# A change to a kernel

A Trainium2 kernel in Tile for eight cores. Each change is traced through the code before it is run; then its result is given, and at the end why.

## The inputs

From the reference program:

~~~python
kernel_name = 'mk_flamingo_gated_d1_seqx_r8_996d9e'
~~~

The reference program's inputs, by name, type and shape, before any split over the cores:

~~~text
x: bfloat16 [64, 128, 128]
ctx_768: bfloat16 [64, 120, 96]
g_xattn: bfloat16 [1]
g_ffn: bfloat16 [1]
L0_xattn_Wq: bfloat16 [128, 128]
L0_xattn_bq: bfloat16 [128]
L0_xattn_Wk: bfloat16 [96, 128]
L0_xattn_bk: bfloat16 [128]
L0_xattn_Wv: bfloat16 [96, 128]
L0_xattn_bv: bfloat16 [128]
L0_xattn_Wo: bfloat16 [128, 128]
L0_xattn_bo: bfloat16 [128]
L0_ffn_n1_w: bfloat16 [128]
L0_ffn_n2_w: bfloat16 [128]
L0_ffn_wq: bfloat16 [128, 128]
L0_ffn_wk: bfloat16 [128, 128]
L0_ffn_wv: bfloat16 [128, 128]
L0_ffn_wo: bfloat16 [128, 128]
L0_ffn_qn_w: bfloat16 [8]
L0_ffn_kn_w: bfloat16 [8]
L0_ffn_gate_w: bfloat16 [4, 128]
L0_ffn_e0_up: bfloat16 [256, 128]
L0_ffn_e0_down: bfloat16 [128, 256]
L0_ffn_e1_w1: bfloat16 [256, 128]
L0_ffn_e1_w2: bfloat16 [256, 128]
L0_ffn_e1_down: bfloat16 [128, 256]
L0_ffn_e2_l1: bfloat16 [256, 128]
L0_ffn_e2_l2: bfloat16 [256, 256]
L0_ffn_e2_l3: bfloat16 [256, 256]
L0_ffn_e2_l4: bfloat16 [128, 256]
L0_ffn_e3_down: bfloat16 [128, 128]
L0_ffn_e3_up: bfloat16 [256, 128]
L0_ffn_e3_out: bfloat16 [128, 256]
~~~

## The kernel

This version passes the check below.

~~~python
import numpy as np
import ml_dtypes
import concourse.tile as tile
from concourse import bass, mybir
AF = mybir.ActivationFunctionType
ALU = mybir.AluOpType
AX = mybir.AxisListType
BF = mybir.dt.bfloat16
F32 = mybir.dt.float32
FH = mybir.dt.float16
CORES = ("core_a", "core_b", "hbm")
NB = 8
GB = 2
NG = NB // GB
T = 128
C = 128
SK = 120
CC = 96
H = 16
HD = 8
SCALE = HD ** -0.5
LN_EPS = 1e-5
RMS_EPS = 1.1920929e-07
BIG = 1e30
HUGE = 3.3895313892515355e38
def input_shard_spec():
    return {"x": (CORES, None, None), "ctx_768": (CORES, None, None)}
def const_tables():
    p = np.arange(128)
    eye = np.eye(128)
    e16 = (p[:, None] // 8 == np.arange(16)[None, :]).astype(np.float64)
    selw = np.zeros((128, 240))
    selw[:, 112:128] = e16
    selT = np.zeros((128, 8, 128))
    for b in range(8):
        selT[16 * b + p // 8, b, p] = 1.0
    cm = np.zeros((128, 4, 64))
    q = np.arange(64)
    cm[0:64] = (p[0:64, None] <= q[None, :])[:, None]
    on1 = np.zeros((128, 56))
    on1[:, 24:32] = 1.0
    on2 = np.zeros((128, 48))
    on2[0:64, 16:24] = 1.0
    on2[64:128, 24:32] = 1.0
    bf = lambda a: a.reshape(128, -1).astype(ml_dtypes.bfloat16)
    mask = (((p // 8) % 4)[:, None] == np.arange(4)[None, :]).astype(np.float32)
    rep = np.zeros((128, 128))
    rep[p % 8, p] = 1.0
    return {
        "f32": np.concatenate([mask, np.full((128, 4), -0.5, np.float32), np.full((128, 16), -1.0, np.float32),
                               np.stack([-(p % 2.0), np.ones(128)], axis=1).astype(np.float32)], axis=1),
        "fp16": eye.astype(np.float16),
        "eye": np.concatenate([bf(eye), bf(on1)], axis=1),
        "late": np.concatenate([bf(selw), bf(cm), bf(rep), bf(on2)], axis=1),
        "selT": bf(selT),
    }
def kernel(tc, ins, outs):
    nc = tc.nc
    out = outs[0]
    W = {k[3:]: v for k, v in ins.items() if k.startswith("L0_")}
    with (
        tc.sbuf_pool(name="const", bufs=1) as cst,
        tc.sbuf_pool(name="work", bufs=4) as wk,
        tc.sbuf_pool(name="prob", bufs=6) as pp,
        tc.psum_pool(name="pv", bufs=1) as ppv,
        tc.psum_pool(name="mm", bufs=3) as pmm,
    ):
        tab = {k: (nc.inline_tensor(v, name="tab_" + k), v.shape) for k, v in const_tables().items()}
        xs = cst.tile([T, NB, C], BF, name="xs")
        ys = cst.tile([SK, NB, CC], BF, name="ys")
        def load(eng, name, src, shape, dt):
            t = cst.tile(shape, dt, name=name)
            eng.dma_start(out=t[:], in_=src)
            return t
        def ctab(eng, k, dt):
            return load(eng, "k_" + k, tab[k][0][:, :], list(tab[k][1]), dt)
        def xload(g, eng):
            s = slice(g * GB, (g + 1) * GB)
            eng.dma_start(out=xs[:, s, :], in_=ins["x"][s].rearrange("b t c -> t b c"))
        def yload(g, eng):
            s = slice(g * GB, (g + 1) * GB)
            eng.dma_start(out=ys[:, s, :], in_=ins["ctx_768"][s].rearrange("b t c -> t b c"))
        def col(name, n=128, eng=None):
            return load(eng or nc.sync, "c_" + name, W[name][:].unsqueeze(1), [n, 1], BF)
        sy, po = nc.sync, nc.gpsimd
        def part(t, src, eng, a, b):
            eng.dma_start(out=t[:, a:b, :], in_=src[a:b].rearrange("b t c -> t b c"))
        x_in, y_in = ins["x"], ins["ctx_768"]
        part(xs, x_in, sy, 0, 2)
        part(ys, y_in, nc.scalar, 0, 2)
        eye = ctab(sy, "eye", BF)
        ident, on1 = eye[:, 0:128], eye[:, 128:184]
        kf = ctab(nc.scalar, "f32", F32)
        mask, pw4, pw1 = kf[:, 0:4], kf[:, 4:8], kf[:, 8:24]
        wx = {}
        for n, r, e in (("Wk", CC, sy), ("Wv", CC, po), ("Wq", C, po)):
            wx[n] = load(e, "x" + n, W["xattn_" + n][:, :], [r, 128], BF)
        identh = ctab(sy, "fp16", FH)
        bk_b = col("xattn_bk")
        bq_b = col("xattn_bq")
        nc.scalar.preload_act_table_set("natural_log_exp_and_others")
        part(xs, x_in, sy, 2, 8)
        part(ys, y_in, sy, 2, 8)
        gts = cst.tile([128, 2], BF, name="gts")
        po.dma_start(out=gts[:, 0:1], in_=ins["g_xattn"][:].partition_broadcast(128))
        po.dma_start(out=gts[:, 1:2], in_=ins["g_ffn"][:].partition_broadcast(128))
        wx["Wo"] = load(sy, "xWo", W["xattn_Wo"][:, :], [C, 128], BF)
        bv_b = col("xattn_bv")
        bo_r = load(sy, "bo_r", W["xattn_bo"][:].partition_broadcast(2), [2, 128], BF)
        wn = {}
        def wload(n, rows, cols, eng):
            blk = max(1, rows // 128)
            p = min(rows, 128)
            wn[n] = load(eng, "n_" + n, W["ffn_" + n].rearrange("(k p) c -> p k c", p=p), [p, blk, cols], BF)
        n1_b = col("ffn_n1_w")
        for n in ("wq", "wk", "wv", "wo"):
            wload(n, 128, 128, sy)
        late = ctab(sy, "late", BF)
        selw, cmask, rep, on2 = late[:, 0:240], late[:, 240:496], late[:, 496:624], late[:, 624:672]
        qkn = cst.tile([8, 2], BF, name="qkn")
        for j, n in enumerate(("ffn_qn_w", "ffn_kn_w")):
            sy.dma_start(out=qkn[:, j:j + 1], in_=W[n][:].unsqueeze(1))
        selT_t = ctab(sy, "selT", BF)
        selT = selT_t[:].rearrange("p (b a) -> p b a", b=8)
        n2row = load(sy, "n2row", W["ffn_n2_w"][:].partition_broadcast(128), [128, 128], BF)
        wload("gate_w", 4, 128, sy)
        for n in ("e2_l1", "e3_up", "e0_up", "e1_w1", "e1_w2"):
            wload(n, 256, 128, sy)
        wload("e2_l2", 256, 256, sy)
        wload("e2_l3", 256, 256, sy)
        wload("e3_down", 128, 128, sy)
        for n in ("e0_down", "e1_down", "e2_l4", "e3_out"):
            wload(n, 128, 256, sy)
        warm = cst.tile([128, 512], BF, name="warm")
        nc.vector.memset(warm[:], 0.0)
        ones1 = cst.tile([2, 128], BF, name="ones1")
        nc.vector.memset(ones1[:], 1.0)
        pv2 = ppv.tile([128, 2, 2, T], F32, name="pv")
        def heat(n):
            for _ in range(n):
                nc.tensor.matmul(pv2[:], lhsT=warm[:, 0:128], rhs=warm[:], start=True, stop=True)
        cb = cst.tile([128, 4], F32, name="cb")
        for i, v in enumerate((LN_EPS, 0.0, RMS_EPS)):
            nc.vector.memset(cb[:, i:i + 1], v)
        vx = cst.tile([SK, 24 + NB * H * 32], FH, name="vx")
        vs = cst.tile([128, 24 + NB * H * 32], FH, name="vs")
        vz = cst.tile([128, 16 + NB * 8 * 32], FH, name="vz")
        def zero(t, margin, n, G):
            a = 0 if G == 0 else margin + G * GB * n * 32
            b = margin + (G + 1) * GB * n * 32
            nc.gpsimd.memset(t[:, a:b].bitcast(F32), 0.0)
        def blocks(t, margin, G, n, off, parts=slice(0, 128)):
            a = margin + G * GB * n * 32
            return t[parts, a:a + GB * n * 32].rearrange("p (n e) -> p n e", e=32)[:, :, off:off + 8]
        zero(vx, 24, H, 0)
        def fcol(src, name, parts=128):
            t = cst.tile([parts, 1], F32, name=name)
            nc.gpsimd.tensor_copy(t[:], src)
            return t
        bkc, bqc = fcol(bk_b[:], "bkc"), fcol(bq_b[:], "bqc")
        n1c = fcol(n1_b[:], "n1c")
        for G in range(1, NG):
            zero(vx, 24, H, G)
        for G in range(NG):
            zero(vs, 24, H, G)
            zero(vz, 16, 8, G)
        tg = cst.tile([128, 2], F32, name="tg")
        wT = {}
        wo_s = wx["Wo"]
        brow = cst.tile([2, 128], BF, name="brow")
        wqk = cst.tile([128, 1], F32, name="wqk")
        yT = cst.tile([CC, NB, SK], BF, name="yT")
        kTx = cst.tile([128, NB, SK], FH, name="kTx")
        x1 = cst.tile([T, NB, C], F32, name="x1")
        mvx = cst.tile([T, NB, 2], F32, name="mvx")
        rsx = cst.tile([T, NB], F32, name="rsx")
        def grp(G):
            return slice(G * GB, (G + 1) * GB)
        def trans(dst, src, kparts):
            idn = identh if src.dtype == FH else ident
            nc.tensor.transpose(dst, src, idn[0:kparts, 0:kparts])
        def heads8(ap):
            return ap.rearrange("p b (h d) -> p (b h) d", d=8)
        def bn(dst, src):
            st = wk.tile([T, 6], F32, name="st")
            nc.vector.bn_stats(st[:], src)
            nc.vector.bn_aggr(dst, st[:])
        def rsqrt_act(dst, src, bias, scale=1.0):
            nc.scalar.activation(dst, src, AF.Ln, scale=scale, bias=cb[:, bias:bias + 1])
            nc.scalar.activation(dst, dst, AF.Exp, scale=-0.5)
        def masked(src):
            dst = wk.tile([128, GB, 4, T], FH, name="qbd")
            for j in range(4):
                nc.vector.tensor_scalar(dst[:, :, j, :], src, mask[:, j:j + 1], None, op0=ALU.mult)
            return dst
        qx, aTx, sop, aTs, mop = {}, {}, {}, {}, {}
        def x_stats(bs):
            for b in bs:
                bn(mvx[:, b, :], xs[:, b, :])
            yield
            rsqrt_act(rsx[:, bs[0]:bs[-1] + 1], mvx[:, bs[0]:bs[-1] + 1, 1], 0)
            yield
        def cross_pre(G):
            gs, bs = grp(G), range(G * GB, (G + 1) * GB)
            ps = pmm.tile([128, GB, 128], BF, name="mm")
            for i, b in enumerate(bs):
                trans(ps[0:CC, i, 0:SK], ys[:, b, :], SK)
            if G == 0:
                for _ in x_stats([0, 1]):
                    pass
            yield
            nc.vector.tensor_copy(yT[:, gs, :], ps[0:CC, :, 0:SK])
            xn = wk.tile([T, GB, C], FH, name="xn")
            for i, b in enumerate(bs):
                nc.vector.tensor_scalar(xn[:, i, :], xs[:, b, :], mvx[:, b, 0:1], rsx[:, b:b + 1],
                                        op0=ALU.subtract, op1=ALU.mult)
            yield 1
            ps = pmm.tile([128, GB, 128], FH, name="mm")
            for i in range(GB):
                trans(ps[:, i, :], xn[:, i, :], 128)
            yield 1
            xnT = wk.tile([C, GB, T], FH, name="xnT")
            nc.vector.tensor_copy(xnT[:], ps[:])
            kv = pmm.tile([128, 512], F32, name="mm")
            nc.tensor.matmul(kv[:, 0:GB * SK], lhsT=wx["Wk"][:], rhs=yT[:, gs, :], start=True, stop=True)
            for i, b in enumerate(bs):
                nc.tensor.matmul(kv[0:SK, 256 + 128 * i:384 + 128 * i], lhsT=yT[:, b, :], rhs=wx["Wv"][:],
                                 start=True, stop=True)
            yield 1
            nc.scalar.activation(kTx[:, gs, :], kv[:, 0:GB * SK].rearrange("p (b k) -> p b k", b=GB),
                                 AF.Identity, bias=bkc[:])
            nc.vector.tensor_copy(blocks(vx, 24, G, H, 0, slice(0, SK)),
                                  kv[0:SK, 256:512].rearrange("p (h d) -> p h d", d=8))
            ps = pmm.tile([128, GB, 128], F32, name="mm")
            nc.tensor.matmul(ps[:], lhsT=wx["Wq"][:], rhs=xnT[:], start=True, stop=True)
            yield
            qT = wk.tile([128, GB, T], FH, name="qT")
            nc.scalar.activation(qT[:], ps[:], AF.Identity, bias=bqc[:])
            yield
            qx[G] = masked(qT[:])
        def cross_S(G, i, s):
            for g in range(4):
                r = slice(32 * g, 32 * g + 32)
                nc.tensor.matmul(s[g // 2][0:SK, g % 2, :], lhsT=kTx[r, G * GB + i, :], rhs=qx[G][r, i, :, :],
                                 start=True, stop=True, tile_position=(32 * g, 0))
        def cross_PV(G, i, pv, sm, P):
            for dst, ones in ((pv, False), (sm, True)):
                for j in range(4):
                    for g in range(4):
                        p = 24 + ((G * GB + i) * H + 4 * g + j) * 32 - 8 * j
                        lhsT = on1[0:SK, 24 - 8 * j:56 - 8 * j] if ones else vx[0:SK, p:p + 32]
                        nc.tensor.matmul(dst[32 * g:32 * g + 32, :], lhsT=lhsT,
                                         rhs=P[g // 2][0:SK, g % 2, j * 128:(j + 1) * 128],
                                         start=(j == 0), stop=(j == 3), tile_position=(0, 32 * g),
                                         skip_group_check=True)
        def self_S(G, i, s):
            qbd, kn = sop[G][0:2]
            mm = nc.tensor.matmul
            for g in range(4):
                r = slice(32 * g, 32 * g + 32)
                mm(s[g // 2][:, g % 2, 0:256], lhsT=kn[r, i, :], rhs=qbd[r, i, :, 64:128], start=True, stop=True,
                   tile_position=(32 * g, 0), skip_group_check=True)
            for t in range(2):
                for g in range(4):
                    r = slice(32 * g, 32 * g + 32)
                    mm(s[g // 2][64 * t:64 * t + 64, g % 2, 256:384], lhsT=kn[r, i, 0:64],
                       rhs=qbd[r, i, t::2, 0:64], start=True, stop=True, tile_position=(32 * g, 64 * t),
                       skip_group_check=True)
        def self_mask(p):
            hi = p[64:128, :, 0:384].rearrange("p g (a q) -> p g a q", q=64)
            nc.gpsimd.affine_select(hi, hi, pattern=[[0, 2], [0, 6], [1, 64]], base=0, channel_multiplier=-1,
                                    compare_op=ALU.is_ge, fill=0.0)
            lo = p[0:64, :, 256:384]
            nc.vector.tensor_tensor(lo, lo, cmask[0:64].rearrange("p (g q) -> p g q", g=2), op=ALU.mult)
        def self_PV(G, i, pv, sm, P):
            b = G * GB + i
            mm = nc.tensor.matmul
            for dst, ones in ((pv, False), (sm, True)):
                for j in range(4):
                    for g in range(4):
                        p = 24 + (b * H + 4 * g + j) * 32 - 8 * j
                        lhsT = on1[:, 24 - 8 * j:56 - 8 * j] if ones else vs[:, p:p + 32]
                        mm(dst[32 * g:32 * g + 32, 64:128], lhsT=lhsT,
                           rhs=P[g // 2][:, g % 2, j * 64:(j + 1) * 64],
                           start=(j == 0), stop=(j == 3), tile_position=(0, 32 * g), skip_group_check=True)
                for c in range(2):
                    for g in range(4):
                        p = 16 + (b * 8 + 2 * g + c) * 32 - 16 * c
                        lhsT = on2[:, 16 - 16 * c:48 - 16 * c] if ones else vz[:, p:p + 32]
                        mm(dst[32 * g:32 * g + 32, 0:64], lhsT=lhsT,
                           rhs=P[g // 2][:, g % 2, 256 + 64 * c:320 + 64 * c],
                           start=(c == 0), stop=(c == 1), tile_position=(0, 32 * g), skip_group_check=True)
        def norm(slot, dst, scale=None):
            rec = wk.tile([128, T], F32, name="rec")
            nc.scalar.activation(rec[:], pv2[:, slot, 1], AF.Ln)
            nc.scalar.activation(rec[:], rec[:], AF.Exp, scale=-1.0)
            yield
            if scale is not None:
                nc.vector.scalar_tensor_tensor(dst, pv2[:, slot, 0], scale, rec[:], op0=ALU.mult, op1=ALU.mult)
            else:
                nc.vector.tensor_tensor(dst, pv2[:, slot, 0], rec[:], op=ALU.mult)
        def wtrans(n, scale=None, zero=False, dt=BF):
            src = wn[n]
            p, blk, cols = src.shape[0], src.shape[1], src.shape[2]
            kb = cols // 128
            t = cst.tile([128, kb, blk * p], dt, name="t_" + n)
            if zero:
                nc.gpsimd.memset(t[:, :, 0:32], 0.0)
            ps = pmm.tile([128, kb, blk * p], BF, name="mm")
            for k in range(kb):
                for b in range(blk):
                    trans(ps[:, k, b * p:(b + 1) * p], src[:, b, k * 128:(k + 1) * 128], p)
            yield
            if scale is not None:
                nc.vector.tensor_scalar(t[:], ps[:], scale, None, op0=ALU.mult)
            elif zero:
                nc.vector.tensor_copy(t[:, :, 32:], ps[:, :, 32:])
            else:
                nc.vector.tensor_copy(t[:], ps[:])
            wT[n] = t
            yield 1
        def consts():
            tge = cst.tile([128, 2], F32, name="tge")
            nc.scalar.activation(tge[:], gts[:], AF.Exp, scale=2.0)
            yield 1
            nc.vector.tensor_scalar(tge[:], tge[:], 1.0, None, op0=ALU.add)
            nc.vector.reciprocal(tg[:], tge[:])
            nc.vector.tensor_scalar(tg[:], tg[:], -2.0, 1.0, op0=ALU.mult, op1=ALU.add)
            ps = pmm.tile([128, 512], F32, name="mm")
            nc.tensor.matmul(ps[0:2, 0:128], lhsT=bv_b[:].to_broadcast([C, 2]), rhs=wo_s[:], start=True, stop=True)
            yield
            bsum = cst.tile([2, 128], F32, name="bsum")
            nc.vector.tensor_tensor(bsum[:], bo_r[:], ps[0:2, 0:128], op=ALU.add)
            nc.vector.tensor_scalar(bsum[:], bsum[:], tg[0:2, 0:1], None, op0=ALU.mult)
            bhi = cst.tile([2, 128], BF, name="bhi")
            nc.vector.tensor_copy(bhi[:], bsum[:])
            nc.vector.scalar_tensor_tensor(bsum[:], bhi[:], kf[0:2, 24:25], bsum[:], op0=ALU.mult, op1=ALU.add)
            nc.vector.tensor_scalar(brow[:], bsum[:], kf[0:2, 25:26], None, op0=ALU.mult)
            yield 1
            for n in ("wq", "wk", "wv"):
                yield from wtrans(n, scale=n1c[:], dt=FH)
            yield from wtrans("wo", zero=True)
            ps = pmm.tile([128, 512], F32, name="mm")
            nc.tensor.matmul(ps[:, 0:2], lhsT=rep[0:8, :], rhs=qkn[:], start=True, stop=True)
            yield
            qkw = cst.tile([128, 2], F32, name="qkw")
            nc.vector.tensor_copy(qkw[:], ps[:, 0:2])
            nc.vector.tensor_tensor(wqk[:], qkw[:, 0:1], qkw[:, 1:2], op=ALU.mult)
        def moe_weights(names):
            for n in names:
                yield from wtrans(n, zero=n in ("e0_down", "e1_down", "e3_out", "e2_l4"))
        def chain_a(G):
            gs, bs = grp(G), range(G * GB, (G + 1) * GB)
            aT = aTx[G]
            ps = pmm.tile([T, GB, C], F32, name="mm")
            nc.tensor.matmul(ps[:], lhsT=ident, rhs=xs[:, gs, :], start=True, stop=False)
            nc.tensor.matmul(ps[:], lhsT=ones1[:], rhs=brow[:].unsqueeze(1).to_broadcast([2, GB, 128]),
                             start=False, stop=False)
            for i in range(GB):
                nc.tensor.matmul(ps[:, i, :], lhsT=aT[:, i, :], rhs=wo_s[:], start=False, stop=(i == GB - 1))
            yield
            nc.scalar.copy(x1[:, gs, :], ps[:])
            yield
            mv = wk.tile([T, GB, 2], F32, name="mv")
            for i, b in enumerate(bs):
                bn(mv[:, i, :], x1[:, b, :])
            rv = wk.tile([T, 2, GB], F32, name="rv")
            nc.vector.tensor_scalar(rv[:, 0], mv[:, :, 1], LN_EPS, None, op0=ALU.add)
            nc.vector.tensor_scalar(rv[:, 1], mv[:, :, 1], 1.0 + RMS_EPS, RMS_EPS * LN_EPS,
                                    op0=ALU.mult, op1=ALU.add)
            yield
            rsqrt_act(rv[:], rv[:], 1)
            yield
            hh = wk.tile([T, GB, C], FH, name="hh")
            for i, b in enumerate(bs):
                nc.vector.tensor_scalar(hh[:, i, :], x1[:, b, :], mv[:, i, 0:1], rv[:, 1, i:i + 1],
                                        op0=ALU.subtract, op1=ALU.mult)
            z = wk.tile([T, GB, C], F32, name="z")
            for i, b in enumerate(bs):
                nc.gpsimd.tensor_scalar(z[:, i, :], x1[:, b, :], mv[:, i, 0:1], rv[:, 0, i:i + 1],
                                        op0=ALU.subtract, op1=ALU.mult)
            yield 1
            ps = pmm.tile([128, GB, 128], FH, name="mm")
            for i in range(GB):
                trans(ps[:, i, :], hh[:, i, :], 128)
            yield
            hT = wk.tile([C, GB, T], FH, name="hT")
            nc.vector.tensor_copy(hT[:], ps[:])
            yield 1
            ps = pmm.tile([128, 2, GB, T], F32, name="mm")
            for a, n in enumerate(("wq", "wk")):
                nc.tensor.matmul(ps[:, a], lhsT=wT[n][:, 0, :], rhs=hT[:], start=True, stop=True)
            yield 1
            raw = wk.tile([128, 2, GB, T], FH, name="raw")
            nc.scalar.copy(raw[:], ps[:])
            ps = pmm.tile([128, 2, GB, 128], F32, name="mm")
            for i in range(GB):
                nc.tensor.matmul(ps[:, 0, i, :], lhsT=hT[:, i, :], rhs=wT["wv"][:, 0, :], start=True, stop=True)
            for i in range(GB):
                nc.tensor.matmul(ps[64:128, 1, i, :], lhsT=hT[:, i, 0:64], rhs=wT["wv"][:, 0, :],
                                 start=True, stop=True, tile_position=(0, 64))
            yield
            sq = wk.tile([128, 2, GB, T], FH, name="sq")
            nc.vector.tensor_tensor(sq[:], raw[:], raw[:], op=ALU.mult)
            nc.vector.tensor_copy(blocks(vs, 24, G, H, 0), heads8(ps[:, 0]))
            nc.gpsimd.tensor_copy(
                blocks(vz, 16, G, 8, 0, slice(0, 64)),
                blocks(vs, 24, G, H, 0, slice(0, 64)).rearrange("p (c t) d -> p c t d", t=2)[:, :, 0, :])
            nc.vector.tensor_copy(
                blocks(vz, 16, G, 8, 8, slice(64, 128)),
                ps[64:128, 1].rearrange("p b (c t d) -> p (b c) t d", t=2, d=8)[:, :, 1, :])
            yield
            ps = pmm.tile([128, T], F32, name="mm")
            n = 2 * GB
            for k in range(n):
                nc.tensor.matmul(ps[:], lhsT=selw[:, 112 - 16 * k:240 - 16 * k], rhs=sq[:, k // GB, k % GB, :],
                                 start=(k == 0), stop=(k == n - 1))
            yield
            rs = wk.tile([128, T], F32, name="rs")
            nc.scalar.activation(rs[:], ps[:], AF.Ln, scale=1.0 / HD, bias=cb[:, 2:3])
            rsb = wk.tile([128, T], FH, name="rsb")
            nc.scalar.activation(rsb[:], rs[:], AF.Exp, scale=-0.5)
            yield 1
            ps = pmm.tile([128, 2, GB, T], F32, name="mm")
            for k in range(n):
                nc.tensor.matmul(ps[:, k // GB, k % GB, :], lhsT=selT[:, k, :], rhs=rsb[:], start=True, stop=True)
            yield
            qn = wk.tile([128, GB, T], FH, name="qT")
            nc.vector.tensor_tensor(qn[:], raw[:, 0], ps[:, 0], op=ALU.mult)
            kn = wk.tile([128, GB, T], FH, name="kn")
            nc.vector.scalar_tensor_tensor(kn[:], raw[:, 1], wqk[:, 0:1], ps[:, 1], op0=ALU.mult, op1=ALU.mult)
            yield
            sop[G] = (masked(qn[:]), kn, z)
        def chain_b(G):
            gs, z, aT = grp(G), sop[G][2], aTs[G]
            ps = pmm.tile([T, GB, C], F32, name="mm")
            for i in range(GB):
                nc.tensor.matmul(ps[:, i, :], lhsT=aT[:, i, :], rhs=wT["wo"][:, 0, :], start=True, stop=True)
            yield
            x2 = wk.tile([T, GB, C], F32, name="x2")
            nc.vector.tensor_tensor(x2[:], z[:], ps[:], op=ALU.add)
            mv = wk.tile([T, GB, 2], F32, name="mv2")
            for i in range(GB):
                bn(mv[:, i, :], x2[:, i, :])
            ms = wk.tile([T, GB], F32, name="ms")
            nc.vector.tensor_tensor(ms[:], mv[:, :, 0], mv[:, :, 0], op=ALU.mult)
            nc.vector.tensor_tensor(ms[:], ms[:], mv[:, :, 1], op=ALU.add)
            yield
            r3 = wk.tile([T, GB], F32, name="r3")
            if G < NG - 2:
                rsqrt_act(r3[:], ms[:], 2)
            else:
                nc.gpsimd.tensor_scalar(r3[:], ms[:], RMS_EPS, None, op0=ALU.add)
                nc.gpsimd.tensor_tensor(r3[:], r3[:], pw4[:, 0:GB], op=ALU.pow)
            yield
            xf = wk.tile([T, GB, C], FH, name="xf")
            for i in range(GB):
                nc.vector.scalar_tensor_tensor(xf[:, i, :], x2[:, i, :], r3[:, i:i + 1], n2row[:],
                                               op0=ALU.mult, op1=ALU.mult)
            base = wk.tile([T, GB, C], F32, name="base")
            nc.gpsimd.tensor_scalar(base[:], x2[:], tg[:, 1:2], None, op0=ALU.mult)
            nc.gpsimd.tensor_tensor(base[:], base[:], x1[:, gs, :], op=ALU.add)
            yield 1
            ps = pmm.tile([128, GB, 128], FH, name="mm")
            for i in range(GB):
                trans(ps[:, i, :], xf[:, i, :], 128)
            yield
            xfT = wk.tile([C, GB, T], FH, name="xfT")
            nc.vector.tensor_copy(xfT[:], ps[:])
            mop[G] = [xfT, base]
            if G % 2:
                yield 1
                yield from gates(G // 2)
        gw = {}
        def gates(Q):
            gp, n4 = nc.vector, 2 * GB
            ps = pmm.tile([T, n4, 4], F32, name="mm")
            for i in range(n4):
                nc.tensor.matmul(ps[:, i, :], lhsT=mop[2 * Q + i // GB][0][:, i % GB, :],
                                 rhs=wT["gate_w"][:, 0, :], start=True, stop=True)
            yield
            t4 = lambda nm: wk.tile([T, n4, 4], F32, name=nm)
            bc4 = lambda a: a.unsqueeze(2).to_broadcast([T, n4, 4])
            lg = t4("lg")
            gp.tensor_scalar(lg[:], ps[:], -HUGE, HUGE, op0=ALU.max, op1=ALU.min)
            mx = wk.tile([T, n4], F32, name="mx")
            gp.tensor_reduce(mx[:], lg[:], axis=AX.X, op=ALU.max)
            d = t4("gd")
            gp.tensor_tensor(d[:], lg[:], bc4(mx[:]), op=ALU.subtract)
            yield
            e = t4("ge")
            if Q == 0:
                nc.scalar.activation(e[:], d[:], AF.Exp)
            else:
                th = t4("gth")
                nc.scalar.activation(th[:], d[:], AF.Tanh, scale=0.5)
            rk = t4("grk")
            gp.memset(rk[:], 0.0)
            for s in range(1, 4):
                n = 4 - s
                ge = t4("gge")
                gp.tensor_tensor(ge[:, :, 0:n], lg[:, :, 0:n], lg[:, :, s:4], op=ALU.is_ge)
                gp.tensor_tensor(rk[:, :, s:4], rk[:, :, s:4], ge[:, :, 0:n], op=ALU.add)
                gp.scalar_tensor_tensor(rk[:, :, 0:n], rk[:, :, 0:n], 1.0, ge[:, :, 0:n],
                                        op0=ALU.add, op1=ALU.subtract)
            yield
            if Q == 1:
                den = t4("gden")
                gp.tensor_scalar(den[:], th[:], -1.0, 1.0, op0=ALU.mult, op1=ALU.add)
                gp.reciprocal(den[:], den[:])
                gp.scalar_tensor_tensor(e[:], th[:], 1.0, den[:], op0=ALU.add, op1=ALU.mult)
            sel = t4("gsel")
            gp.scalar_tensor_tensor(sel[:], rk[:], 1.5, e[:], op0=ALU.is_lt, op1=ALU.mult)
            den2 = t4("gden2")
            gp.scalar_tensor_tensor(den2[:], e[:], 1e-8, sel[:], op0=ALU.mult, op1=ALU.add)
            sm = wk.tile([T, n4], F32, name="gsm")
            gp.tensor_reduce(sm[:], den2[:], axis=AX.X, op=ALU.add)
            gp.reciprocal(sm[:], sm[:])
            gp.tensor_scalar(sm[:], sm[:], tg[:, 1:2], None, op0=ALU.mult)
            w = t4("gw")
            gp.tensor_tensor(w[:], sel[:], bc4(sm[:]), op=ALU.mult)
            gw[Q] = w
        active = []
        class Job:
            def __init__(self, gen, then=None, fast=False, need=1):
                self.gen, self.then, self.done, self.fast = gen, then, False, fast
                self.need, self.held = need, 0
            def step(self):
                if self.done or self.need and sum(j.held for j in active if j is not self) >= 3:
                    return
                try:
                    self.held, self.need = self.need, None
                    self.need = next(self.gen) or 0
                except StopIteration:
                    self.done, self.held = True, 0
                    if self.then:
                        self.then()
            def finish(self):
                n = 0
                while not self.done:
                    advance()
                    n += 1
                if n:
                    print("FORCED", n, self.gen.__name__)
        def start(gen, then=None, fast=False, need=1):
            j = Job(gen, then, fast, need)
            active.append(j)
            return j
        def advance(fast_only=False):
            for j in list(active):
                if fast_only and not j.fast:
                    continue
                j.step()
                if j.done:
                    active.remove(j)
        pre, ca = {}, {}
        batches = [(k, G, i) for k in "cs" for G in range(NG) for i in range(GB)]
        nb = len(batches)
        s_t, p_t = {}, {}
        def emit_S(b):
            k, G, i = batches[b]
            (pre if k == "c" else ca)[G].finish()
            s_t[b] = []
            for h in range(2):
                s = psc.tile([128, 2, 512], F32, name="sc")
                s_t[b].append(s)
            (cross_S if k == "c" else self_S)(G, i, s_t[b])
        def emit_exp(b):
            k, G, i = batches[b]
            p_t[b] = []
            parts, width = (SK, 512) if k == "c" else (128, 384)
            for s in s_t.pop(b):
                p = pp.tile([128, 2, 512], BF, name="p")
                nc.scalar.activation(p[0:parts, :, 0:width], s[0:parts, :, 0:width], AF.Exp, scale=SCALE)
                p_t[b].append(p)
        def emit_PV(b):
            k, G, i = batches[b]
            (cross_PV if k == "c" else self_PV)(G, i, pv2[:, i, 0], pv2[:, i, 1], p_t.pop(b))
            if i == 0:
                (aTx if k == "c" else aTs)[G] = wk.tile([C, GB, T], FH, name="aT" + k)
            dst = (aTx if k == "c" else aTs)[G][:, i, :]
            def then():
                if k == "c":
                    ca[G] = start(chain_a(G))
                else:
                    start(chain_b(G))
            start(norm(i, dst, tg[:, 0:1] if k == "c" else None), then if i == GB - 1 else None, need=0)
        res = [cst.tile([T, GB, C], BF, name=f"res{G}") for G in range(NG)]
        every = [cst.tile([T, 8, GB * C], BF, name=f"every{G}") for G in range(NG)]
        outv = out.rearrange("(r g b) t c -> g b t r c", g=NG, b=GB)
        def exchange(G):
            with tc.collective(replica_groups=[list(range(8))], shared_outs=[every[G][:]], sems=1) as cc:
                (recv,) = cc.sems
                inc = cc.remote_dma_broadcast_einops(every[G][:], res[G][:].rearrange("p b c -> p (b c)"),
                                                     remote_sem=recv, repeat="R p f -> S p R f")
                cc.wait_inc(recv, inc, acquire=[every[G][:]])
            ev = every[G][:].rearrange("p r (b c) -> b p r c", b=GB)
            for b in range(GB):
                nc.sync.dma_start(out=outv[G, b], in_=ev[b])
        N = GB * T
        blk = lambda t: [t[:, k, :] for k in range(t.shape[1])]
        def ups(wn_, rhs_blocks, nblk):
            ps = pmo.tile([128, 2, N], F32, name="up")
            for o in range(nblk):
                for k, r in enumerate(rhs_blocks):
                    nc.tensor.matmul(ps[:, o, :], lhsT=wT[wn_][:, k, o * 128:(o + 1) * 128], rhs=r,
                                     start=(k == 0), stop=(k == len(rhs_blocks) - 1))
            return ps
        def down(G, e, hid, dn, last=False):
            ps = pmm.tile([T, GB, C], F32, name="mm")
            for i in range(GB):
                for k in range(2):
                    nc.tensor.matmul(ps[:, i, :], lhsT=hid[:, k, i * T:(i + 1) * T], rhs=wT[dn][:, k, :],
                                     start=(k == 0), stop=(k == 1))
            yield
            base, w = mop[G][1], gw[G // 2]
            for i in range(GB):
                acc = base[:, i, :]
                nc.vector.scalar_tensor_tensor(res[G][:, i, :] if last else acc, ps[:, i, :],
                                               w[:, (G % 2) * GB + i, e:e + 1], acc, op0=ALU.mult, op1=ALU.add)
            if last:
                exchange(G)
        def moe_units(G):
            st = {}
            def xr():
                mop_ready(G)
                return [mop[G][0][:].rearrange("p b t -> p (b t)")]
            def unit(nm, wname, src, nblk, after=None):
                def pe():
                    st["ps" + nm] = ups(wname, xr() if src is None else blk(st[src]), nblk)
                def act():
                    t = wk.tile([128, nblk, N], BF, name=nm)
                    nc.scalar.activation(t[:], st["ps" + nm][:, 0:nblk, :], AF.Gelu)
                    st[nm] = t
                    if after:
                        start(after())
                return pe, act
            def pe_g():
                st["w1"] = ups("e1_w1", xr(), 2)
                st["w2"] = ups("e1_w2", xr(), 2)
            def act_g():
                t1 = wk.tile([128, 2, N], BF, name="t1")
                nc.scalar.activation(t1[:], st["w1"][:], AF.Tanh, scale=0.5)
                def rest():
                    u1 = wk.tile([128, 2, N], BF, name="u1")
                    nc.vector.scalar_tensor_tensor(u1[:], t1[:], 1.0, st["w1"][:], op0=ALU.add, op1=ALU.mult)
                    h1 = wk.tile([128, 2, N], BF, name="h1")
                    nc.vector.scalar_tensor_tensor(h1[:], u1[:], 0.5, st["w2"][:], op0=ALU.mult, op1=ALU.mult)
                    yield 1
                    yield from down(G, 1, h1, "e1_down")
                start(rest(), need=0)
            return [
                unit("a2", "e2_l1", None, 2),
                unit("a3", "e3_down", None, 1),
                unit("h0", "e0_up", None, 2, lambda: down(G, 0, st["h0"], "e0_down")),
                unit("b2", "e2_l2", "a2", 2),
                (pe_g, act_g),
                unit("h3", "e3_up", "a3", 2, lambda: down(G, 3, st["h3"], "e3_out")),
                unit("h2", "e2_l3", "b2", 2, lambda: down(G, 2, st["h2"], "e2_l4", last=True)),
            ]
        def mop_ready(G):
            while G not in mop:
                assert active
                advance()
        ET = mybir.EngineType
        with tc.manual_schedule(engines={ET.PE, ET.Activation, ET.DVE}):
            with tc.psum_pool(name="sc", bufs=2) as psc:
                pre[0] = start(cross_pre(0))
                heat(7)
                for n in (3, 2, 2, 3, 3, 2):
                    pre[0].step()
                    heat(n)
                pre[0].finish()
                emit_S(0)
                start(x_stats(list(range(2, NB))), need=0)
                start(consts(), need=0)
                for b in range(nb):
                    k, G, i = batches[b]
                    if k == "c" and i == 0 and G + 1 < NG:
                        pre[G + 1] = start(cross_pre(G + 1))
                    if b == 4:
                        start(moe_weights(("gate_w", "e2_l1", "e3_down", "e2_l2", "e1_w1", "e2_l3")))
                    if b == 6:
                        start(moe_weights(("e0_up", "e3_up", "e1_w2", "e0_down", "e3_out", "e1_down", "e2_l4")))
                    emit_exp(b)
                    advance()
                    if b and batches[b - 1][0] == "s":
                        emit_PV(b - 1)
                    advance()
                    if b + 1 < nb:
                        emit_S(b + 1)
                    if k == "c":
                        emit_PV(b)
                    else:
                        for p in p_t[b]:
                            self_mask(p)
                    advance()
                emit_PV(nb - 1)
                while any(j.gen.__name__ == "norm" for j in active):
                    advance()
            with tc.psum_pool(name="up", bufs=4, reuse_waits="tile") as pmo:
                mu = [un for G in range(NG) for un in moe_units(G)]
                mu[0][0]()
                mu[1][0]()
                for n in range(len(mu)):
                    mu[n][1]()
                    if n + 2 < len(mu):
                        mu[n + 2][0]()
                    advance()
                while active:
                    advance()
~~~

## The check

Each version is built for the chip and then run in the instruction-level simulator with its race detector on. The run must end, and the outputs must be finite and agree with the reference within bounds. A version can fail by a data race, a semaphore race, a deadlock, NaN or inf, wrong values, a read of memory that it has not written, or a refusal by the build. The simulator fills memory that was never written with NaN and refuses most reads of bytes that still belong to an earlier tile. Tile gives a tile its slot at its first write; tiles of one tag take their slots in the order in which the code first writes them, while other ready work may be reordered; a deadlock over slots is found when the kernel is built.

## Change 1, to the kernel above

~~~diff
--- before.py
+++ after.py
@@ -542,9 +542,9 @@
                     n += 1
                 if n:
                     print("FORCED", n, self.gen.__name__)
-        def start(gen, then=None, fast=False, need=1):
+        def start(gen, then=None, fast=False, need=1, front=False):
             j = Job(gen, then, fast, need)
-            active.append(j)
+            active.insert(0 if front else len(active), j)
             return j
         def advance(fast_only=False):
             for j in list(active):
@@ -672,17 +672,21 @@
                     heat(n)
                 pre[0].finish()
                 emit_S(0)
-                start(x_stats(list(range(2, NB))), need=0)
+                xst = x_stats(list(range(2, NB)))
+                next(xst)
                 start(consts(), need=0)
                 for b in range(nb):
                     k, G, i = batches[b]
-                    if k == "c" and i == 0 and G + 1 < NG:
-                        pre[G + 1] = start(cross_pre(G + 1))
                     if b == 4:
                         start(moe_weights(("gate_w", "e2_l1", "e3_down", "e2_l2", "e1_w1", "e2_l3")))
                     if b == 6:
                         start(moe_weights(("e0_up", "e3_up", "e1_w2", "e0_down", "e3_out", "e1_down", "e2_l4")))
                     emit_exp(b)
+                    if b in (0, 1, 3):
+                        if b == 0:
+                            next(xst)
+                        g1 = {0: 1, 1: 2, 3: 3}[b]
+                        pre[g1] = start(cross_pre(g1), front=True)
                     advance()
                     if b and batches[b - 1][0] == "s":
                         emit_PV(b - 1)
~~~

### Trace

1. The diff, in its order.
   - `start` gains `front=False`, and `active.append(j)` becomes `active.insert(0 if front else len(active), j)`. It touches only the Python list that decides emission order.
   - `start(x_stats(list(range(2, NB))), need=0)` becomes `xst = x_stats(...)` with one `next(xst)`. It touches `mvx` and tag `st`.
   - The start of `cross_pre(G + 1)` at b = 0, 2, 4 is removed.
   - At b in (0, 1, 3), after `emit_exp(b)`, `pre[g1]` starts for g1 = 1, 2, 3 at the front. b = 0 first takes a second `next(xst)`, which writes `rsx`. This touches tags `mm`, `xn`, `xnT`, `qT`, `qbd`, and `yT`, `kTx`, `vx`.

2. `x_stats` run by hand. The first `next` runs `bn(mvx[:, b, :], xs[:, b, :])` for b = 2..7 and stops at the first `yield`. The second runs `rsqrt_act(rsx[:, 2:8], mvx[:, 2:8, 1], 0)` and stops at the second `yield`. Two calls meet two yields, so no StopIteration escapes; the generator is left unfinished with nothing after the yield. Is `rsx` written before `cross_pre(1)` reads `rsx[:, b:b + 1]`? The call precedes `start(cross_pre(1))` in the same b = 0 block, so the writer comes first in program order and Tile derives the wait. The bias `cb[:, 0:1]` is set by memset much earlier. The six `st` tiles use four slots, each read by `bn_aggr` right after its write on the same engine, so a slot is always freed ahead.

3. Does `pre[G]` exist when `emit_S` calls `pre[G].finish()`? The batches 0,1 / 2,3 / 4,5 / 6,7 are G = 0..3. `emit_S(2)` runs at b = 1 and `pre[1]` was made at b = 0; `emit_S(4)` runs at b = 3, after `pre[2]` at b = 1; `emit_S(6)` runs at b = 5, after `pre[3]` at b = 3. Every key is present.

4. The `mm` slots: can overlapping `cross_pre` jobs overfill three? `step` refuses when `self.need` is set and the others hold 3 or more. Such a step, with `self.need` set, is therefore taken with others at 2 or fewer, and the total of `held` stays at 3 or below. A holder always sees at most 2 among the others, so it can always move, and `finish` makes progress. Where one step drains and allocates (`xnT` copy then `kv`; `kTx`/`vx` then the `Wq` tile), the reads of the old tile are emitted before the new tile's first write, so the awaited release never lies behind it.

5. `front=True` moves `consts` behind in each pass. Does `norm` still find `tg` written, and `chain_a` its weights? Let A1, A2, A3 be the three advances of a trip.
   - b = 0, active [pre1, consts]. A1: pre1 transposes y (holds 1), consts writes `tge`. A2: pre1 writes `yT` and `xn`; consts writes `tg` and issues its matmul. `emit_PV(0)` appends norm0. A3: pre1 transposes `xn`, consts writes `brow`, norm0 issues Ln and Exp.
   - b = 1, active [pre2, pre1, consts, norm0]. A1: pre2 step 1 sees 1 held, pre1's `kv` sees 1, consts' `wq` sees 2 and is admitted; norm0 reads `tg`, written at b = 0 A2. A2: pre2 drains to 0, pre1 allocates the `Wq` tile, `wT["wq"]` is set.
   - `emit_S(2)` forces two advances: pre1 writes `qT` then `qx[1]`, pre2 reaches `kv`, and `wT["wk"]` is set. It prints FORCED, which is only a print. A3: pre2 allocates its `Wq` tile, consts transposes `wv`, and norm1 begins.

6. A middle trip. b = 2 A1: pre2 writes `qT`, `wT["wv"]` is set, norm1 ends and starts `chain_a(0)`. A2: `qx[2]` is made, consts starts `wo`, and chain_a step 1 reads `brow` and `aTx[0]`, both written. A3: `wT["wo"]`. At b = 3 consts makes `wqk` in A2. chain_a(0) reads `wT["wq"]` at step 8, about b = 4, and `wqk` at step 14, about b = 6. Each name is set before its lookup.

7. Tag `qbd`, four slots. Does an earlier `qx` make a fifth tile wait on a later read? `qx[0]` is last read in `cross_S(0,1)`, emitted at b = 0; `qx[1]` at b = 2; `qx[2]` at b = 4; `qx[3]` at b = 6. The fifth tile is `sop[0]`, about b = 7, after `qx[0]`'s readers. Later, `sop[0..3]` are at most four live tiles, and `self_S` of G = 0 is not needed for the fourth. Tags `xn`, `xnT`, `qT` hold at most two or three live tiles at once. The worry closes on the counts.

8. Does writing `vx` for G = 2 early disturb `cross_PV` of G = 1? A window is `vx[0:SK, p:p + 32]` with p = 24 + 32n − 8j. At j = 0 it ends exactly where block n + 1 starts; at j = 3 it starts 24 columns before block n, past block n − 1's eight values. Group 2's data at n ≥ 64 is outside every G = 1 window. The zeros for each group were emitted by `zero(vx, 24, H, G)` before the loop, so the memset precedes the write. `kTx` and `yT` are written in per-group slices.

9. `sc` and `pv2`. Two `sc` tiles of two banks are refilled by `emit_S(b+1)` only after `emit_exp(b)`, in the unchanged order. PV(2) overwrites slot 0 at b = 2; norm0's last read was emitted at b = 1 A1. PV(3) overwrites slot 1 at b = 3; norm1 read it at b = 2 A1. Bank sharing between slots stays under Tile's ordering, and with both engines in program order those waits point backwards only.

10. The end. The last pre job, pre3, is done by about b = 5, and by `finish` at the latest. `moe_weights` starts at b = 4 and b = 6 as before, with fourteen steps per list of seven names and three advances per trip to b = 15, so the names exist when `moe_units` looks them up. No tile or operand form is new, so no space or engine rule is touched.

11. Weighing. The riskiest access is norm0's read of `tg[:, 0:1]` at b = 1 A1, since consts was pushed behind the front jobs; the consts step at b = 0 A2, admitted with nothing held, closes it. Next is `rsx` in `cross_pre(1)`, closed by the second `next(xst)`. No fault was met, so the forecast is that the change is a safe reordering of emission.

Verdict before the run: it passes the check (chance of passing: 90 in 100).

### Result

The version passed the check.

## Why change 1 passed

A near version read memory that it had not written, or went out of bounds:

~~~text
concourse.bass_interp.WorkerFailure: Worker process crashed during simulation: 1 (exit code 1), 2 (exit code 1), 3 (exit code 1), 4 (exit code 1), 6 (exit code 1), 7 (exit code 1), 8 (exit code 1)
Worker 1 raised RuntimeError: Attempt to read data for sbuf tensor rsx_223 (id: 58) accessed memory that's uninitialized
(The other workers' errors are in this exception's `raised`, and on stderr.)
~~~

From that version to this one:

~~~diff
--- before.py
+++ after.py
@@ -673,11 +673,9 @@
                 pre[0].finish()
                 emit_S(0)
-                xst = start(x_stats(list(range(2, NB))), need=0)
+                xst = x_stats(list(range(2, NB)))
+                next(xst)
                 start(consts(), need=0)
                 for b in range(nb):
                     k, G, i = batches[b]
-                    if b in (0, 1, 3):
-                        g1 = {0: 1, 1: 2, 3: 3}[b]
-                        pre[g1] = start(cross_pre(g1), front=True)
                     if b == 4:
                         start(moe_weights(("gate_w", "e2_l1", "e3_down", "e2_l2", "e1_w1", "e2_l3")))
@@ -685,6 +683,9 @@
                         start(moe_weights(("e0_up", "e3_up", "e1_w2", "e0_down", "e3_out", "e1_down", "e2_l4")))
                     emit_exp(b)
-                    if b == 0:
-                        xst.finish()
+                    if b in (0, 1, 3):
+                        if b == 0:
+                            next(xst)
+                        g1 = {0: 1, 1: 2, 3: 3}[b]
+                        pre[g1] = start(cross_pre(g1), front=True)
                     advance()
                     if b and batches[b - 1][0] == "s":
~~~

The most fragile place is `rsx`. `cross_pre(1)` reads `rsx[:, b:b + 1]` for b = 2 and 3 in its second step, and only the second step of `x_stats` writes those columns. The rule comes from the code: these are Python generators, so emission order decides which access Tile sees first, and a read emitted before the write has no writer to wait for.

In this version the first `next(xst)` emits the `bn` calls and the second, at b = 0, emits `rsqrt_act(rsx[:, 2:8], ...)`. Both precede `start(cross_pre(1), front=True)`, so the write is traced first.

The near version put `cross_pre(1)` at the front with `x_stats` still a job, making the list [pre1, xst, consts], and then called `xst.finish()`. `finish` calls `advance()`, which steps every job in order. Pass 1 emitted pre1's transposes and the `bn` calls; pass 2 emitted pre1's `xn` reads of `rsx` before xst wrote it. The message, "sbuf tensor rsx_223 ... uninitialized", names that tile.

In the earlier passing kernel the list was [xst, consts, pre1], so the write came first in pass 2.

On a chip. No chip run of this version is shown, and a pass in the simulator leaves that open.

The trace in hindsight. The forecast was right. Step 2 decided it: it closed the `rsx` read on the second `next` before `start(cross_pre(1))`, which the near version's run supports. Step 11 ranked `tg` above `rsx`; the `tg` order recounts correctly, with consts writing it at b = 0 A2 and norm0 reading it at b = 1 A1.

Step 10 is false in "fourteen steps per list of seven names": the b = 4 list has six names, so twelve yielding steps; only the b = 6 list has seven and fourteen. Twelve trips from b = 4 give 36 main advances, so its conclusion survives, although refusals by `held` were not counted there. The pass settles that every `wT` name existed when looked up.

To carry over. When a generator-scheduled producer is moved relative to a consumer put at the front of the job list, list the emission order of each `advance` pass and check that the write is emitted before the first read; a `finish()` that steps all jobs does not run the producer alone.
